# A change to a kernel

A Trainium2 kernel in Tile. Each change is traced through the code before it is run; then its result is given, and at the end why.

## The inputs

The reference program's inputs, by name, type and shape:

~~~text
x: float32 [4, 512, 512]
ctx_2048: float32 [4, 64, 512]
itok_Sx4_0_63: int32 [512, 4]
g_xattn: float32 [2]
g_ffn: float32 [2]
L0_xattn_desc_router: float32 [64, 512]
L0_xattn_W_q: float32 [512, 512]
L0_xattn_b_q: float32 [512]
L0_ffn_gate_w: float32 [32, 512]
L0_ffn_bias: float32 [32]
L0_ffn_w_gate: float32 [32, 256, 512]
L0_ffn_w_up: float32 [32, 256, 512]
L0_ffn_w_down: float32 [32, 512, 256]
L0_ffn_sg: float32 [256, 512]
L0_ffn_su: float32 [256, 512]
L0_ffn_sd: float32 [512, 256]
L1_ffn_router_w: float32 [8, 512]
L1_ffn_gate_w: float32 [8, 512, 352]
L1_ffn_up_w: float32 [8, 512, 352]
L1_ffn_down_w: float32 [8, 352, 512]
L1_ffn_s_gate_w: float32 [512, 704]
L1_ffn_s_gate_b: float32 [704]
L1_ffn_s_up_w: float32 [512, 704]
L1_ffn_s_up_b: float32 [704]
L1_ffn_s_down_w: float32 [704, 512]
L1_ffn_s_down_b: float32 [512]
~~~

## The kernel

This version passes the check below. Parts that the changes do not touch are left out, as marked.

~~~python
import math
from contextlib import ExitStack
import concourse.bass as bass
import concourse.tile as tile
from concourse import mybir
from concourse._compat import with_exitstack
from concourse.masks import make_identity
F32 = mybir.dt.float32
I32 = mybir.dt.int32
BF16 = mybir.dt.bfloat16
AF = mybir.ActivationFunctionType
ALU = mybir.AluOpType
AX = mybir.AxisListType
PSUM = bass.MemoryType.PSUM
DRAM = bass.MemoryType.DRAM
P = 128
B, S, D = 4, 512, 512
T = B * S
NT = T // P
TB = S // P
DC = D // P
N = 64
KSET = 4
HEADS = 16
HD = D // HEADS
E0, K0, I0, CAP = 32, 6, 256, 192
SCALE0 = 1.5
LIMIT0 = 10.0
HC = CAP - P
NT2 = 3 * E0 // 2
YS = 2 * CAP + 1
NS = E0 // 2 * YS
E1, I1 = 8, 352
NT4 = (2 * T + E1 * (P - 1)) // P
NTS = 2 * T // P + E1 // 2
ALL = 9
FETCH = [K0] * ALL + [5, 4, 3, 3, 3, 2, 2]
NROW = 9
ORDER = """
s*4 e3 s e3 s*2 e3 s e3 s*3 e2 s e3 k e2 e3 s*4 e3 s n0 e2 n0 s*2 e2 s n0 e3 t0 n0 t0 n0 s e2 s t0 s e2 t0 s*3 k s q
s e2 s*5 d0 a0 d0 e2 s a0 s a1 a0 s*5 d0 s*2 d0 s d0*2 a1 s*2 l0 n1 a0 n1*3 d0 t1*3 a0 d0 n1 t1 l0 a1 s l0 l1 a1 d1
a1 s a0 s a1 s n3*2 d1 l1 d1 s n3 s*2 d1 l1 t3 n3 s*2 d0 d1 d0 n3 s*2 t3 s*2 t3 s*2 r0 t3 d1 r0 s*3 n2*2 d1 n2 d3 t2
d1 d3 t2 d1 n2*2 t2*2 l3 l2 d2 r0 l3 l2 d1 d2 l3 d2 l2 d2 r1 p d2 r1 p d2 p r1 p d3*2 p*3 r1 d2 r0 d2 p d3 d2 p d2
d3 p d3 w d3*2 w d3 p
"""
FIRST_ORDER = """
j*4 z*2 c0*2 j*2 z c0 j b0 j c0 z c1*3 b0 c1 x0 z x1 j f0*2 j f1 f0 m0 f1*2 m0 m1 m0 m1 j m1 c2 n0 h0 c2*2 j c2
j h0 c2 b1 c2 h0 c2*2 t0*3 i0 t0 j n1 i1*2 x2 b1 i1 h1 t1*2 f2 t1*2 f2*2 g0*2 m2*5 r0 n2 r0 e1 r0 e1 r0 h2*3 e1
h2*5 t2*5 r0 t2*3 g1 e1 g1 r1 e1 r1*2 e0 r1 e0*2 e1*2 o e0 o*3 e0 o e1 o*2 e0 o e0 r1 e0
"""
NYK = 7
NAHEAD = 19
SUMS = """
3 7 0 4 8 3 7 0 4 8 3 7 0 4 8 3 7 0 4 12 8 0 12 4 8 8 0 4 12 7 15 11 1 7 3 11 3 11 15 1 13 13 13 9 9 5 1 9 9 1 5
5 9 5 5 1 5 1 6 2 10 6 6 6 2 6 14 2 2 2 14 10 10 2 10 6
"""
NW = 3
NW0 = 4
WROW = 2 * DC * I1
FROM = 43
IS = [2 * P + P // 2, 3 * P]
GROUPS = [[TB * b + g for b in range(B)] for g in range(TB)]
EARLY = 2
PLACE = {t: (g, j) for g, ts in enumerate(GROUPS) for j, t in enumerate(ts)}
EPS = 1e-5
BIG = 3.0e38
SENT = -3.3e38
HIT = 3.3e38
EXP = [1.000000032258689, 0.4999999419164143, 0.16666430800008777, 0.041668004726484326,
       0.008374195651311374, 0.0013843606757282282]
ATANH = [2.0000000079251326, 0.6666631453227477, 0.4002491838338203, 0.2796046659571802,
         0.28179035143824765]
@with_exitstack
def flamingo_gated(
    ctx: ExitStack,
    tc: tile.TileContext,
    x, xT, ctxs, kblk, vblk, itok, g_xattn, g_ffn,
    descT, w_q, b_q,
    gate0T, bias0, wgu0, wd0, wsgu0, wsd0,
    gate1T, wgu1, wd1, wsgu1a, wsgu1b, wsd1, sgb1, sub1, sdb1,
    out,
):
    nc = tc.nc
    V, A, G, PE = nc.vector, nc.scalar, nc.gpsimd, nc.tensor
    const = ctx.enter_context(tc.tile_pool(name="const", bufs=1))
    dram = ctx.enter_context(tc.tile_pool(name="dram", bufs=1, space=DRAM))
    sm = ctx.enter_context(tc.tile_pool(name="sm", bufs=2))
    work = ctx.enter_context(tc.tile_pool(name="work", bufs=2))
    ps_t = ctx.enter_context(tc.tile_pool(name="ps_t", bufs=2, space=PSUM))
    ps = ctx.enter_context(tc.tile_pool(name="ps", bufs=2, space=PSUM))
    h_dram = dram.tile([T, D + E0], F32, name="h_dram")
    y_dram = dram.tile([NS + P, D], F32, name="y_dram")
    cnt_dram = dram.tile([(NT + 1) * E0, P], F32, name="cnt_dram")
    h4_dram = dram.tile([T, D], F32, name="h4_dram")
    y4_dram = dram.tile([2 * T, D], F32, name="y4_dram")
    xs = [const.tile([P, D], F32, name=f"x{t}") for t in range(NT)]
    lnT = [const.tile([P, DC, S], F32, name=f"lnT{g}") for g in range(B)]
    descT_sb = const.tile([P, DC, N], F32, name="descT_sb")
    nc.sync.dma_start(out=descT_sb, in_=descT)
    wq_sb = []
    for ec in range(DC):
        wq = work.tile([P, D], F32, name=f"wq{ec}", tag="row", bufs=NROW)
        nc.sync.dma_start(out=wq, in_=w_q[ec * P : (ec + 1) * P, :])
        wq_sb.append(wq)
    bq_sb = const.tile([P, DC], F32, name="bq_sb")
    nc.sync.dma_start(out=bq_sb, in_=b_q)
    itok_sb = const.tile([P, TB, KSET], I32, name="itok_sb")
    nc.sync.dma_start(out=itok_sb, in_=itok.rearrange("(s p) k -> p s k", p=P))
    for h in range(2):
        nc.scalar.dma_start(out=lnT[h], in_=xT[h])
    gx = const.tile([P, 2], F32, name="gx")
    nc.scalar.dma_start(out=gx, in_=g_xattn.partition_broadcast(P))
    gf = const.tile([P, 2], F32, name="gf")
    nc.scalar.dma_start(out=gf, in_=g_ffn.partition_broadcast(P))
    ctx_sb = const.tile([P, B // 2, D], F32, name="ctx_sb")
    gate0_sb = const.tile([P, DC, E0], F32, name="gate0_sb")
    bias0_sb = const.tile([P, E0], F32, name="bias0_sb")
    gate1_sb = const.tile([P, DC, E1], F32, name="gate1_sb")
    for g in range(B):
        if g == 2:
            for h in range(2):
                nc.sync.dma_start(out=lnT[g + h], in_=xT[g + h])
        for t in GROUPS[g]:
            nc.sync.dma_start(out=xs[t], in_=x[t * P : (t + 1) * P, :])
        if g == 0:
            nc.sync.dma_start(out=ctx_sb, in_=ctxs.rearrange("(k r) n d -> (r n) k d", r=2))
        if g == 1:
            nc.sync.dma_start(out=gate0_sb, in_=gate0T)
            nc.sync.dma_start(out=bias0_sb, in_=bias0.partition_broadcast(P))
    nc.sync.dma_start(out=gate1_sb, in_=gate1T)
    A.activation(gx, gx, AF.Tanh)
    A.activation(gf, gf, AF.Tanh)
    ident = const.tile([P, P], F32, name="ident")
    make_identity(nc, ident)
    ones = const.tile([P, P], F32, name="ones")
    V.memset(ones, 1.0)
    tri = const.tile([P, P], F32, name="tri")
    G.affine_select(
        out=tri, in_=ones, compare_op=ALU.is_gt, fill=0.0, base=0,
        pattern=[[1, P]], channel_multiplier=-1,
    )
    inv_n = const.tile([P, P], F32, name="inv_n")
    V.memset(inv_n, 1.0 / N)
    tokid = const.tile([P, NT], I32, name="tokid")
    G.iota(tokid, pattern=[[P, NT]], base=0, channel_multiplier=1)
    tok1 = const.tile([P, NT], F32, name="tok1")
    G.tensor_scalar(tok1, tokid, 1.0, None, ALU.add)
    scope12 = ExitStack()
    sm12 = scope12.enter_context(tc.tile_pool(name="sm12", bufs=1))
    tri1 = sm12.tile([P, P], F32, name="tri1")
    G.tensor_tensor(tri1, tri, ident, ALU.add)
    ident2 = sm12.tile([P, N], F32, name="ident2")
    G.tensor_tensor(ident2, ident[:, :N], ident[:, N:], ALU.add)
    iota_i = sm12.tile([P, N], I32, name="iota_i")
    G.iota(iota_i, pattern=[[1, N]], base=0, channel_multiplier=0)
    iota_f = sm12.tile([P, N], F32, name="iota_f")
    G.tensor_copy(iota_f, iota_i)
    NQ = NT2 // 3
    slot_no = const.tile([P, NQ, 3], F32, name="slot_no")
# ... lines 160 to 164 left out
    odd = const.tile([P, NQ, 3], F32, name="odd")
# ... lines 166 to 168 left out
    expert_i = sm12.tile([P, NQ, 3], I32, name="expert_i")
    G.iota(expert_i, pattern=[[2, NQ], [0, 3]], base=0, channel_multiplier=0)
    expert = const.tile([P, NQ, 3], F32, name="expert")
    G.tensor_copy(expert, expert_i)
    G.tensor_tensor(expert, expert, odd, ALU.add)
    neg4e = const.tile([P, NQ, 3], F32, name="neg4e")
    G.tensor_scalar(neg4e, expert, -float(P // E0), None, ALU.mult)
    zrow_i = sm12.tile([P, NQ, 2], I32, name="zrow_i")
    G.iota(zrow_i, pattern=[[-YS, NQ], [-2 * CAP, 2]], base=NS, channel_multiplier=1)
    zrow = sm12.tile([P, NQ, 2], F32, name="zrow")
    G.tensor_copy(zrow, zrow_i)
    way = sm12.tile([P, NQ, 2], F32, name="way")
    G.memset(way, -1.0)
    G.memset(way[:, :, 1], 1.0)
    wall = const.tile([P, NW, WROW + 3 * D], F32, name="wall")
# ... lines 184 to 187 left out
    def rsqrt_near(y, w, a):
        q = w[1]
        V.tensor_scalar(y.bitcast(I32), a.bitcast(I32), -0.5, 1597463007.0, ALU.mult, ALU.add)
        V.tensor_tensor(w[0], y, y, ALU.mult)
        V.tensor_tensor(w[0], w[0], a, ALU.mult)
        V.tensor_scalar(q, w[0], 0.375, -1.25, ALU.mult, ALU.add)
        V.tensor_tensor(q, q, w[0], ALU.mult)
        V.scalar_tensor_tensor(y, q, 1.875, y, ALU.add, ALU.mult)
    def rsqrt(a, n, tag):
        y = sm.tile([P, n], F32, name=f"rs_{tag}", tag=f"rs_{n}")
        w = sm.tile([P, 2, n], F32, name=f"rw_{tag}", tag=f"rw_{n}")
        rsqrt_near(y, (w[:, 0], w[:, 1]), a)
        w = w[:, 0]
        V.tensor_tensor(w, y, y, ALU.mult)
        V.scalar_tensor_tensor(w, w, -0.5, a, ALU.mult, ALU.mult)
        V.scalar_tensor_tensor(y, w, 1.5, y, ALU.add, ALU.mult)
        return y
    def rsqrt_beside(a, n, tag, scale=1.0):
        y = sm.tile([P, n], F32, name=f"rs_{tag}", tag=f"rs_{n}")
        w = sm.tile([P, 2, n], F32, name=f"rw_{tag}", tag=f"rw_{n}")
# ... lines 208 to 220 left out
    def exp_parts(e, c, m, q):
        magic = 12582912.0
        V.tensor_scalar(c, c, -87.0, None, ALU.max)
        V.tensor_scalar(m, c, 1.4426950408889634, magic, ALU.mult, ALU.add)
        V.tensor_scalar(m, m, magic, None, ALU.subtract)
        V.scalar_tensor_tensor(c, m, -0.693359375, c, ALU.mult, ALU.add)
        V.scalar_tensor_tensor(c, m, 2.12194440e-4, c, ALU.mult, ALU.add)
        V.tensor_scalar(q, c, EXP[-1], None, ALU.mult)
        for a in EXP[-2::-1]:
            V.scalar_tensor_tensor(q, q, a, c, ALU.add, ALU.mult)
        V.tensor_scalar(c.bitcast(I32), m, 127.0, 8388608.0, ALU.add, ALU.mult)
        V.scalar_tensor_tensor(e, q, 1.0, c, ALU.add, ALU.mult)
    def exp_neg(e, a, n, tag):
        m = sm.tile([P, n], F32, name=f"em_{tag}", tag=f"em_{tag}")
        q = sm.tile([P, n], F32, name=f"eq_{tag}", tag=f"eq_{tag}")
        exp_parts(e, a, m, q)
    def transposed(dst, src, name, part=slice(0, P)):
        pt = ps_t.tile([P, DC, P], F32, name=name, tag="pt")
        for c in range(DC):
            PE.transpose(pt[:, c, :], src[:, c * P : (c + 1) * P], ident)
        A.copy(dst, pt[:, :, part])
    def top_picks(s, k, width, v8, rep, mr):
        n = s.shape[1]
        for j in range(n):
            V.max(out=v8[:, j, :], in_=s[:, j, :width])
        V.tensor_copy(rep[:, :, :k], v8[:, :, :k])
        for j in range(n):
            V.match_replace(
                out=mr[:, j, :], in_to_replace=rep[:, j, :], in_values=s[:, j, :], imm_value=HIT
            )
    before = ExitStack()
    ENG = mybir.EngineType
    before.enter_context(tc.manual_schedule(engines={ENG.PE, ENG.DVE, ENG.Activation, ENG.Pool}))
    inv_sqrt_d = 1.0 / math.sqrt(D)
    NP = 2 * TB
    def tiles2(p):
        return [GROUPS[2 * p + a][k] for k in range(B) for a in range(2)]
    zero = work.tile([P, D], F32, name="zero", tag="row", bufs=NROW)
    G.memset(zero, 0.0)
    full = sm12.tile([E0, P], F32, name="full")
# ... lines 261 to 264 left out
    chain = sm12.tile([P, 7, NP * E0], F32, name="chain")
    flat = chain.rearrange("p a n -> p (a n)")
    itok_f = sm12.tile([P, TB, KSET], F32, name="itok_f")
    G.tensor_copy(itok_f, itok_sb)
    mask, bm = chain[:, 0, :].rearrange("p (g n) -> p g n", n=N), sm12.tile([P, TB, N], F32, name="bm")
# ... lines 270 to 277 left out
    mT = sm12.tile([P, DC, N], F32, name="mT")
    lim = const.tile([P, 2], F32, name="lim")
    def means1():
        pm = ps.tile([P, D], F32, name="pm", tag="g")
# ... lines 282 to 287 left out
        pb = ps.tile([1, N], F32, name="pb", tag="u")
# ... lines 289 to 293 left out
        msum = sm12.tile([P, 1], F32, name="msum")
        mrow = work.tile([P, D], F32, name="mrow", tag="sg")
# ... lines 296 to 298 left out
        bq_desc = sm12.tile([1, N], F32, name="bq_desc")
        V.tensor_copy(bq_desc, pb)
        yield
        pmt = ps.tile([P, DC + 1, N], F32, name="pmt", tag="u")
# ... lines 303 to 319 left out
    s1 = sm12.tile([P, NP, N + 6], F32, name="s1")
    G.memset(s1[:, :, N:], SENT)
    v1, rep1 = [sm12.tile([P, NP, 8], F32, name=n) for n in ("v1", "rep1")]
    G.memset(rep1, SENT)
    PARTS = [[0], [1], [2, 3]]
    stats1, scores1, wa1, gates1, roots1 = {}, {}, {}, {}, {}
    def tiles1(u):
        return [t for g in PARTS[u] for t in GROUPS[g]]
    def look1(u):
        n = len(tiles1(u))
        s6 = sm12.tile([P, n, 6], F32, name=f"s61_{u}", tag=f"s61_{u}")
        mv = stats1[u] = sm12.tile([P, n, 2], F32, name=f"mv1_{u}", tag=f"mv1_{u}")
        for j, t in enumerate(tiles1(u)):
            V.bn_stats(s6[:, j, :], xs[t])
            V.bn_aggr(mv[:, j, :], s6[:, j, :])
            yield
    def root1(u):
        n = len(tiles1(u))
        va = sm12.tile([P, n], F32, name=f"va1_{u}", tag=f"va1_{u}")
        G.tensor_scalar(va, stats1[u][:, :, 1], EPS, None, ALU.add)
        roots1[u] = rsqrt_beside(va, n, f"a{u}", inv_sqrt_d)
        yield
    def score1(p):
        pss = ps.tile([P, S], F32, name=f"pss{p}", tag="g")
# ... lines 344 to 350 left out
        sT = work.tile([P, S], F32, name=f"sT{p}", tag="sg")
        A.copy(sT, pss)
        scores1[p] = ps_t.tile([P, B, 2 * N], F32, name=f"pst{p}", tag="pt")
# ... lines 354 to 356 left out
    def pick1(u):
        na = len(PARTS[u])
        n = B * na
        a = sm12.tile([P, 2, n], F32, name=f"a1_{u}", tag="a1", bufs=2)
# ... lines 361 to 364 left out
        sv = s.rearrange("p (a k) n -> p a k n", a=na)[:, :, :, :N]
        p, a0 = divmod(PARTS[u][0], 2)
        V.tensor_tensor(
            sv, scores1[p].rearrange("p k (a n) -> p a k n", n=N)[:, a0 : a0 + na],
            rs.rearrange("p (a k) -> p a k", a=na)[:, :, :, None].to_broadcast([P, na, B, N]), ALU.mult,
        )
# ... lines 371 to 382 left out
        wa = wa1[u] = sm12.tile([P, n, N], F32, name=f"wa{u}", tag=f"wa{n}")
# ... lines 384 to 388 left out
    norms2 = [sm12.tile([P, 5, NP], F32, name=f"n2_{p}") for p in range(2)]
    def mix1(u):
# ... lines 391 to 393 left out
        pw = ps_t.tile([P, na, 2, P], F32, name=f"pw{u}", tag="pt")
# ... lines 395 to 398 left out
        wT = work.tile([P, 2, 2, P], F32, name=f"wT{u}", tag="xnT", bufs=3)
        A.copy(wT[:, :na], pw)
        yield
        def sums(kk, a):
            for r in range(2):
                k = 2 * kk + r
                j, i = B * a + k, 2 * k + off + a
                t = tiles1(u)[j]
                po = ps.tile([P, D], F32, name=f"po1_{t}", tag="ou"[(kk * na + a) % 2])
                h = slice(r * N, (r + 1) * N)
                PE.matmul(po, lhsT=wT[h, a, kk, :], rhs=ctx_sb[h, kk, :], start=True, stop=True)
                V.scalar_tensor_tensor(
                    xs[t], po, gates1[u][:, j : j + 1], xs[t], ALU.mult, ALU.add, accum_out=a5[:, 4, i : i + 1]
                )
        def means(c):
            V.tensor_scalar(a5[:, 0, c], a5[:, 4, c], -1.0 / D, None, ALU.mult)
        def squares(i):
            t = tiles2(p)[i]
            sq = work.tile([P, S], F32, name=f"sq{t}", tag="sg")
            A.activation(sq, xs[t], AF.Square, bias=a5[:, 0, i : i + 1], accum_out=a5[:, 1, i : i + 1])
# ... lines 419 to 427 left out
    def cols(t):
        g, j = PLACE[t]
        return lnT[g][:, :, j * P : (j + 1) * P]
    def columns(u):
        off = PARTS[u][0] % 2
        return slice(0, NP) if len(PARTS[u]) == 2 else slice(off, NP, 2)
    scale2 = {}
    def norm2(u):
        n = len(tiles1(u))
        a5 = norms2[PARTS[u][0] // 2]
        nm, ss, va, nb, _ = [a5[:, j, columns(u)] for j in range(5)]
        G.tensor_scalar(va, ss, 1.0 / D, EPS, ALU.mult, ALU.add)
        rs = rsqrt_beside(va, n, f"b{u}")
        G.tensor_tensor(nb, nm, rs, ALU.mult)
        scale2[u] = rs, nb
        yield
    def order2(u):
        return tiles2(1) if len(PARTS[u]) == 2 else tiles1(u)
    hs = {}
    ways = {}
    def rows2_(u):
        rs, nb = scale2[u]
        for j, t in enumerate(order2(u)):
            h = hs[t] = work.tile([P, D], F32, name=f"h{t}", tag="row", bufs=NROW)
            if ways[u] == "A":
                A.activation(h, xs[t], AF.Identity, bias=nb[:, j : j + 1], scale=rs[:, j : j + 1])
            else:
                V.tensor_scalar(h, xs[t], rs[:, j : j + 1], nb[:, j : j + 1], ALU.mult, ALU.add)
            nc.sync.dma_start(out=h_dram[t * P : (t + 1) * P, :D], in_=h)
            yield
    def turn2(u):
        for t in order2(u):
            transposed(cols(t), hs.pop(t), f"pth{t}")
            yield
    class Way:
        def __init__(self, steps, where, key, value):
            self.steps, self.where, self.key, self.value = steps, where, key, value
        def __next__(self):
            self.where[self.key] = self.value
            return next(self.steps)
    lgs = {}
    def logits2(p):
        pl = ps.tile([P, S], F32, name=f"pl{p}", tag="u")
# ... lines 471 to 477 left out
        lT = work.tile([P, S], F32, name=f"lT{p}", tag="sg")
        A.copy(lT[: 2 * E0, :], pl[: 2 * E0, :])
        plt = ps_t.tile([P, B, 2 * E0], F32, name=f"plt{p}", tag="pt")
        for k in range(B):
            PE.transpose(plt[:, k, :], lT[: 2 * E0, k * P : (k + 1) * P], ident[: 2 * E0, : 2 * E0])
        lgs[p] = sm12.tile([P, NP * E0], F32, name=f"lg{p}", tag="lg", bufs=2)
        A.copy(lgs[p], plt.rearrange("p k e -> p (k e)"))
        yield
    s2 = sm12.tile([P, NP, E0 + 2], F32, name="s2")
    G.memset(s2[:, :, E0:], SENT)
    v2, rep2 = [sm12.tile([P, NP, 8], F32, name=n) for n in ("v2", "rep2")]
    G.memset(rep2, SENT)
    sel2 = sm12.tile([P, B, TB, E0], F32, name="sel2")
    rows2 = sm12.tile([P, B, TB, E0], F32, name="rows2")
    G.memset(rows2[:, :, 0, :], 0.0)
    def gate2(p):
# ... lines 494 to 529 left out
        r = sm12.tile([P, NP], F32, name=f"r2_{p}", tag="r2")
# ... lines 531 to 533 left out
        wts = sm12.tile([P, B, 2, E0], F32, name=f"wts{p}", tag="wts")
# ... lines 535 to 541 left out
    def load_w0(w, wgu_d, wd_d):
        wgu = wbuf0[w % NW0][:, : 2 * DC * I0].rearrange("p (c i) -> p c i", c=DC)
        wd = wbuf0[w % NW0][:, 2 * DC * I0 :].rearrange("p (c d) -> p c d", d=D)
        nc.sync.dma_start(out=wgu, in_=wgu_d)
        nc.sync.dma_start(out=wd, in_=wd_d)
        return wgu, wd
    adds = {}
    def shared0(g, wgu, wd):
        it = work.tile([P, I0 // P, S], F32, name=f"it0s_{g}", tag="it")
        for ic in range(I0 // P):
            pg = ps.tile([P, S], F32, name=f"pg0s_{g}_{ic}", tag="g")
            pu = ps.tile([P, S], F32, name=f"pu0s_{g}_{ic}", tag="u")
# ... lines 554 to 560 left out
            sg = work.tile([P, 512], F32, name=f"sg0s_{g}_{ic}", tag="sg")
# ... lines 562 to 565 left out
        for j, t in enumerate(GROUPS[g]):
            po = ps.tile([P, D], F32, name=f"po0s_{t}", tag="o")
# ... lines 568 to 580 left out
    def run(steps):
        for _ in steps:
            pass
    def filler():
        while True:
            pj = ps_t.tile([P, DC, P], F32, name="pj", tag="pt")
            for c in range(DC):
                PE.matmul(pj[:, c, :], lhsT=ones, rhs=ones, start=True, stop=True)
            yield
    def in_steps(order, does):
        does = does | {"j": filler()}
        for what in order.split():
            what, _, n = what.partition("*")
            for _ in range(int(n or 1)):
                next(does[what])
        for what, steps in does.items():
            assert what == "j" or next(steps, steps) is steps, what
    upto = sm12.tile([P, B + 1, E0], F32, name="upto")
    G.memset(upto[:, 0, :], 0.0)
    row_sum = sm12.tile([P, B, E0], F32, name="row_sum")
    look2 = const.tile([P, NT2], I32, name="look2")
    tok2 = const.tile([P, NT2], F32, name="tok2")
    slots2 = slot_no.rearrange("p q r -> p (q r)")
    get2 = const.tile([P, NT2], I32, name="get2")
    rows_of = const.tile([P, NT, 8], I32, name="rows_of")
# ... lines 606 to 609 left out
    def count2():
# ... lines 611 to 615 left out
        pcnt = ps.tile([P, B, P], F32, name="pcnt", tag="u")
# ... lines 617 to 619 left out
        ptot = ps.tile([P, NT, E0], F32, name="ptot", tag="g")
# ... lines 621 to 623 left out
        counts = work.tile([P, B, P], F32, name="counts", tag="row", bufs=NROW)
# ... lines 625 to 633 left out
        ppos = ps.tile([P, NT, E0], F32, name="ppos", tag="o")
# ... lines 635 to 638 left out
        in_tile = sm12.tile([P, 2, E0], F32, name="in_tile")
# ... lines 640 to 648 left out
        lookf = sm12.tile([P, NQ, 3], F32, name="lookf")
# ... lines 650 to 686 left out
    def views4(w):
        wgu = wbuf[w % NW][:, :WROW].rearrange("p (a c i) -> p a c i", a=2, c=DC)
        return wgu, wbuf[w % NW][:, WROW:].rearrange("p (c d) -> p c d", d=D)
    chunks = [(0, P), (P, P), (2 * P, I1 - 2 * P)]
    def views_s4(u, w):
        gu, d = wbuf[w % NW][:, : 2 * DC * IS[u]], wbuf[w % NW][:, 2 * DC * IS[u] :]
        return gu.rearrange("p (a c i) -> p a c i", a=2, c=DC), d[:, : (3 - u) * D].rearrange("p (c d) -> p c d", d=D)
    def load_shared4(u, w, queue=nc.sync):
        wgu, wd = views_s4(u, w)
        queue.dma_start(out=wgu, in_=(wsgu1a, wsgu1b)[u])
        queue.dma_start(out=wd[:, 0:2, :], in_=wsd1[u * IS[0] :, :][: 2 * P, :].rearrange("(c p) d -> p c d", p=P))
        if u == 0:
            for h in range(2):
                queue.dma_start(out=wd[h * N : (h + 1) * N, 2, :], in_=wsd1[2 * P : IS[0], :])
# ... lines 701 to 703 left out
    def parts0(i):
        q, r = divmod(i, 3)
        if r == 1:
            return [(slice(0, HC), 2 * q), (slice(HC, P), 2 * q + 1)]
        return [(slice(0, P), 2 * q + r // 2)]
    def weights0(e):
        weights[e] = load_w0(1 + e, wgu0[e], wd0[e])
    FIND = [range(i, i + 1) for i in range(4)] + [range(i, i + 4) for i in range(4, NT2, 4)]
    found = {}
    def find0(k):
        if k < 4:
            found[k] = work.tile([P, 1, P], F32, name=f"found{k}", tag="row", bufs=NROW)
        else:
            found[k] = work.tile([P, 4, P], F32, name=f"found{k}", tag="xn")
# ... lines 718 to 727 left out
    def count0(k):
        c, n, f = slice(FIND[k][0], FIND[k][-1] + 1), len(FIND[k]), found.pop(k)
        V.tensor_tensor(f[:, :n], f[:, :n], slots2[:, c, None].to_broadcast([P, n, P]), ALU.is_le)
        tok = tok2[:, c]
        ct = sm.tile([P, 4], F32, name=f"ct{k}", tag="ct")
        V.tensor_reduce(ct[:, :n], f[:, :n], AX.X, ALU.add)
        V.tensor_tensor(tok, tok, ct[:, :n], ALU.add)
        V.tensor_scalar(get2[:, c], tok, float(T - 1), None, ALU.min)
    def get0(i):
        rows0[i] = work.tile([P, D + E0], F32, name=f"xb{i}", tag="row", bufs=NROW)
        G.indirect_dma_start(
            out=rows0[i],
            out_offset=None,
            in_=h_dram[:, :],
            in_offset=bass.IndirectOffsetOnAxis(ap=get2[:, i : i + 1], axis=0),
            bounds_check=T - 1,
            oob_is_err=False,
        )
    xbTs = [lnT[q][:, :, : 3 * P] for q in range(2)]
    H0 = P + HC
    def in0(i):
        q, r = divmod(i, 3)
        xb = rows0.pop(i)
        transposed(xbTs[q % 2][:, :, r * P : (r + 1) * P], xb, f"ptb{i}")
        share[i] = sm.tile([P, 1], F32, name=f"share{i}", tag="share", bufs=8)
        for p_, e in parts0(i):
            V.tensor_copy(share[i][p_, :], xb[p_, D + e : D + e + 1])
    def up0(e):
        q, s_ = divmod(e, 2)
        x_ = xbTs[q % 2][:, :, s_ * H0 : (s_ + 1) * H0]
        two = [ps.tile([P, 2, H0], F32, name=f"{n}{e}", tag=n) for n in "gu"]
# ... lines 759 to 765 left out
        sg = work.tile([P, 2, H0], F32, name=f"sgb{e}", tag="sg")
        A.activation(sg, two[0], AF.Silu)
        its[e] = work.tile([P, 2, H0], F32, name=f"itb{e}", tag="it")
        V.tensor_tensor(its[e], two[1], sg, ALU.mult)
    def down0(i):
        po = ps.tile([P, D], F32, name=f"pob{i}", tag="o")
# ... lines 772 to 779 left out
        y = work.tile([P, D], F32, name=f"y{i}", tag="row", bufs=NROW)
        V.tensor_scalar(y, po, share.pop(i), None, ALU.mult)
        return y
    def mean3(b):
        pmn = ps.tile([P, D], F32, name=f"pmn{b}", tag="o")
        h = slice(b % 2 * N, (b % 2 + 1) * N)
        PE.matmul(pmn, lhsT=inv_n[h, :], rhs=ctx_sb[h, b // 2, :], start=True, stop=True)
        for t in range(b * TB, (b + 1) * TB):
            n = N if t % TB == TB - 1 else P
            V.scalar_tensor_tensor(xs[t][:n, :], pmn[:n, :], gx[:n, 1:2], xs[t][:n, :], ALU.mult, ALU.add)
# ... lines 790 to 802 left out
    k2 = sm12.tile([P, NT, 8], F32, name="k2")
# ... lines 804 to 806 left out
    some = [t for t in range(NT) if FETCH[t] < K0]
    over = sm12.tile([P, len(some)], F32, name="over")
    for j, t in enumerate(some):
        V.tensor_scalar(over[:, j : j + 1], k2[:, t, FETCH[t] : FETCH[t] + 1], 0.0, None, ALU.is_gt)
    beyond = const.tile([P, 1], I32, name="beyond")
# ... lines 812 to 823 left out
    def late(i, n):
        if i >= FROM:
            for _ in range(min(n, len(todo) - NASK + NAHEAD)):
                if len(coming) == NYK - 1:
                    add4()
                ask4(i)
    def after0(i):
# ... lines 831 to 852 left out
        if i == 17:
            pov = ps.tile([P, len(some)], F32, name="pov", tag="o")
            PE.matmul(pov, lhsT=ones, rhs=over, start=True, stop=True)
            n_over = sm12.tile([P, 1], F32, name="n_over")
# ... lines 857 to 882 left out
    c4 = ctx.enter_context(tc.tile_pool(name="c4", bufs=1))
    sm4 = ctx.enter_context(tc.tile_pool(name="sm4", bufs=2))
    scope3 = ExitStack()
    between = scope3.enter_context(tc.tile_pool(name="between", bufs=1))
    TURN = [0, 1, 3, 2]
    T2 = 2 * TB
    s4, mr4 = [[c4.tile([P, T2, E1 + 6], F32, name=f"{n}_{i}") for i in range(2)] for n in ("s4", "mr4")]
    v84, rep4 = [[c4.tile([P, T2, 8], F32, name=f"{n}_{i}") for i in range(2)] for n in ("v84", "rep4")]
    sel4 = [c4.tile([P, T2, E1], F32, name=f"sel4_{i}") for i in range(2)]
# ... lines 892 to 894 left out
    prior4 = c4.tile([P, NT + 1, E1], F32, name="prior4")
    G.memset(prior4[:, 0, :], 0.0)
    base_i = c4.tile([P, E1], I32, name="base_i")
    G.iota(base_i, pattern=[[-T, E1]], base=E1 * T, channel_multiplier=0)
    base4 = c4.tile([P, E1], F32, name="base4")
    G.tensor_copy(base4, base_i)
    block4 = c4.tile([P, NT, 2], F32, name="block4")
    block_i = c4.tile([P, NT, 2], I32, name="block_i")
# ... lines 903 to 910 left out
    share4 = c4.tile([P, NT, 2], F32, name="share4")
    past = c4.tile([P, NT4, E1 - 1], F32, name="past")
    neg_i = past.rearrange("p i e -> p (i e)")[:, :P].bitcast(I32)
    G.iota(neg_i, pattern=[[-1, P]], base=-1, channel_multiplier=0)
    neg_p = c4.tile([P, P], F32, name="neg_p")
    G.tensor_copy(neg_p, neg_i)
    cmask = c4.tile([P, N], F32, name="cmask")
# ... lines 918 to 922 left out
    gate1p = c4.tile([P, DC, 32], F32, name="gate1p")
    G.memset(gate1p, 0.0)
    G.tensor_copy(gate1p[:, :, :E1], gate1_sb)
    fold = c4.tile([P, E1], F32, name="fold")
# ... lines 927 to 929 left out
    tile_i = c4.tile([P, NT4], I32, name="tile_i")
# ... lines 931 to 935 left out
    tile_f, tile_r, same = [c4.tile([P, NT4], F32, name=n) for n in ("tile_f", "tile_r", "same")]
# ... lines 937 to 939 left out
    part_f = c4.tile([P, 1], F32, name="part_f")
    G.tensor_copy(part_f, tokid[:, 0:1])
    stats4 = [c4.tile([P, 3, TB], F32, name=f"st4_{g}") for g in range(B)]
    def look4(t):
        g, j = PLACE[t]
        V.tensor_scalar(stats4[g][:, 1, j : j + 1], stats4[g][:, 0, j : j + 1], -1.0 / D, None, ALU.mult)
        sq = work.tile([P, D], F32, name=f"sq4_{t}", tag="xn")
        A.activation(
            sq, xs[t], AF.Square, bias=stats4[g][:, 1, j : j + 1], accum_out=stats4[g][:, 2, j : j + 1]
        )
    def fetch(t, k, pool, tag, bufs, rows=NS + P):
        yk = pool.tile([P, D], F32, name=f"yk{t}_{k}", tag=tag, bufs=bufs)
        G.indirect_dma_start(
            out=yk,
            out_offset=None,
            in_=y_dram[:rows, :],
            in_offset=bass.IndirectOffsetOnAxis(ap=rows_of[:, t, k : k + 1], axis=0),
            bounds_check=rows - 1,
            oob_is_err=False,
        )
        return yk
    def open_after(i):
        q, r = divmod(i, 3)
        return 2 * (NQ - 1 - q) + (2, 1, 0)[r]
# ... lines 964 to 968 left out
    NASK = len(todo)
    def ask4(i):
        if todo and (i == NT2 - 1 or len(todo) > NASK - NAHEAD):
            t, k = todo.pop(0)
            rows = NS + P
            assert i == NT2 - 1 or t < ALL and ready[k] <= i
            if t < ALL:
                q, r = divmod(ready[k], 3)
                rows = q * YS + (P, 2 * P + 1, YS)[r]
            coming.append((t, k, fetch(t, k, between, "yk", NYK, rows)))
    def add4():
        t, k, yk = coming.pop(0)
        g, j = PLACE[t]
        if k < FETCH[t] - 1:
            V.tensor_tensor(xs[t], xs[t], yk, ALU.add)
        else:
            V.scalar_tensor_tensor(
                xs[t], xs[t], 1.0, yk, ALU.mult, ALU.add, accum_out=stats4[g][:, 0, j : j + 1]
            )
            look4(t)
    def sums4():
        while coming:
            add4()
            ask4(NT2 - 1)
            yield
    def scales4(g, tag):
        a = sm4.tile([P, 2, TB], F32, name=f"va4_{tag}", tag="va4", bufs=3)
        V.tensor_scalar(a[:, 0, :], stats4[g][:, 2, :], 1.0 / D, EPS, ALU.mult, ALU.add)
        rs = rsqrt(a[:, 0, :], TB, f"ln4_{tag}")
        V.tensor_tensor(a[:, 1, :], stats4[g][:, 1, :], rs, ALU.mult)
        return rs, a[:, 1, :]
    rows4n = {}
    def norm4(g):
        rs, nb = scales4(g, f"d{g}")
        for j, t in enumerate(GROUPS[g]):
            yield
            rows4n[t] = work.tile([P, D], F32, name=f"xn4_{t}", tag="row", bufs=NROW)
            A.activation(rows4n[t], xs[t], AF.Identity, bias=nb[:, j : j + 1], scale=rs[:, j : j + 1])
            nc.sync.dma_start(out=h4_dram[t * P : (t + 1) * P, :], in_=rows4n[t])
        yield
    def turn_in4(g):
        for t in GROUPS[g]:
            transposed(cols(t), rows4n.pop(t), f"pt4_{t}")
            yield
    def logits4(g):
        pl = ps.tile([P, S], F32, name=f"pl4_{g}", tag="u")
        for c in range(DC):
            PE.matmul(pl[32 * c : 32 * c + 32, :], lhsT=gate1p[:, c, :], rhs=lnT[g][:, c, :], start=True, stop=True)
        lT = work.tile([P, S], F32, name=f"lT4_{g}", tag="xn")
        A.copy(lT, pl)
        yield
        pl = ps_t.tile([P, TB, E1], F32, name=f"plt4_{g}", tag="pt")
# ... lines 1021 to 1037 left out
    def places4(i):
        pos = ps.tile([P, T2, E1], F32, name=f"pos4_{i}", tag="u")
        PE.matmul(pos, lhsT=tri, rhs=sel4[i], start=True, stop=False)
        PE.matmul(pos, lhsT=ones, rhs=prior4[:, i * T2 : (i + 1) * T2, :], start=False, stop=True)
        return pos
    keys4, k84, column4, hots = {}, {}, {}, {}
    def route4(i):
# ... lines 1045 to 1055 left out
        col = column4[i] = c4.tile([P, T2, 2], F32, name=f"col4_{i}")
        row = c4.tile([P, T2, 2], F32, name=f"row4_{i}")
# ... lines 1058 to 1061 left out
        yield
        assert not todo
        row = row.rearrange("p t k -> p (t k)")
        hots[i] = []
        for j in range(2):
            hot = between.tile([P, 8, P], BF16, name=f"hot{i}_{j}", tag="yk", bufs=NYK)
            V.tensor_tensor(
                hot, neg_p[:, None, :].to_broadcast([P, 8, P]),
                row[:, 8 * j : 8 * j + 8, None].to_broadcast([P, 8, P]), ALU.is_equal,
            )
            hots[i].append(hot)
            yield
    def shares4(i):
        s, v8, sel, key, k8 = s4[i], v84[i], sel4[i], keys4[i], k84[i]
        p = sm4.tile([P, T2, E1], F32, name=f"p4_{i}", tag="p4", bufs=1)
        a = sm4.tile([P, T2, E1], F32, name=f"a4_{i}", tag="a4", bufs=1)
        V.tensor_tensor(a, s[:, :, :E1], v8[:, :, 0:1].to_broadcast([P, T2, E1]), ALU.subtract)
        exp_neg(p.rearrange("p t e -> p (t e)"), a.rearrange("p t e -> p (t e)"), T2 * E1, "d")
        yield
        V.tensor_tensor(p, p, sel, ALU.mult)
        r = sm4.tile([P, T2], F32, name=f"r4_{i}", tag="r4")
        V.tensor_reduce(r, p, AX.X, ALU.add)
        V.reciprocal(r, r)
        V.tensor_scalar(r, r, gf[:, 1:2], None, ALU.mult)
        V.tensor_tensor(p, p, r[:, :, None].to_broadcast([P, T2, E1]), ALU.mult)
        yield
        for k in range(2):
            V.tensor_tensor(a, key, k8[:, :, k : k + 1].to_broadcast([P, T2, E1]), ALU.is_equal)
            V.tensor_tensor(a, a, p, ALU.mult)
            V.tensor_reduce(share4[:, i * T2 : (i + 1) * T2, k], a, AX.X, ALU.add)
        yield
    gb_sb = c4.tile([P, 2, 3], F32, name="gb_sb")
    ub_sb = c4.tile([P, 2, 3], F32, name="ub_sb")
    nc.sync.dma_start(out=gb_sb, in_=sgb1)
    nc.sync.dma_start(out=ub_sb, in_=sub1)
    def keys3(b, queue=nc.sync):
        if b < 2:
            kb = between.tile([P, DC, 4, N], F32, name=f"kb{b}", tag="kb", bufs=2)
            vb = between.tile([P, HEADS // 2, 2, HD], F32, name=f"vb{b}", tag="vb", bufs=2)
        else:
            w = wbuf0[0][:, b % 2 * W0 // 2 :][:, : W0 // 2]
            kb = w[:, : DC * 4 * N].rearrange("p (c h n) -> p c h n", h=4, n=N)
            vb = w[:, DC * 4 * N :].rearrange("p (g h d) -> p g h d", h=2, d=HD)
        queue.dma_start(out=kb, in_=kblk[b])
        queue.dma_start(out=vb, in_=vblk[b])
        return kb, vb
    spare = [lnT[3], wbuf0[2][:, : DC * S].rearrange("p (c s) -> p c s", s=S)]
    pairs3 = [(2 * pair, 2 * pair + 1) for pair in range(2)]
    kv3 = {b: keys3(b) for b in pairs3[0]}
    for q in range(FROM // 3, NQ):
        pair0(q)
    after0(NT2 - 1)
    loop.close()
    by_hand.close()
    with tc.If(nc.values_load(beyond[0:1, :], min_val=0, max_val=P * NT) > 0):
        for t in some:
            for k in range(FETCH[t], K0):
                V.tensor_tensor(xs[t], xs[t], fetch(t, k, work, "row", NROW), ALU.add)
    by_hand.enter_context(tc.manual_schedule(engines={ENG.PE, ENG.DVE}))
    last = c4.tile([P, 1], F32, name="last")
    V.tensor_copy(last, xs[NT - 1][:, 0:1])
    cneg = c4.tile([P, N], F32, name="cneg")
    V.tensor_scalar(cneg, cmask, 1.0, 10000.0, ALU.subtract, ALU.mult)
    inv_sqrt_hd = 1.0 / math.sqrt(HD)
    queries = []
    def query3():
        rs, nb = scales4(B - 1, "q")
        for j, t in enumerate(GROUPS[B - 1]):
            q = work.tile([P, D], F32, name=f"q{t}", tag="row", bufs=NROW)
            A.activation(q, xs[t], AF.Identity, bias=nb[:, j : j + 1], scale=rs[:, j : j + 1])
            queries.append(q)
    def stage3(pair):
        bs = pairs3[pair]
        last = GROUPS[B - 1][2 * pair : 2 * pair + 2]
        qs = queries[2 * pair : 2 * pair + 2]
        qT2 = work.tile([P, 2, DC, N], F32, name=f"qT{pair}", tag="xnT", bufs=3)
        qTs = [qT2[:, j] for j in range(2)]
        for qT, q, t in zip(qTs, qs, last):
            transposed(qT, q, f"ptq{t}", part=slice(P - N, P))
        yield
        at_, aT_ = [spare[pair][:, c : c + 2, :] for c in (0, 2)]
        at = at_.rearrange("p c (h k) -> p (c h) k", k=N)
        aT = aT_.rearrange("p c (r m) -> p (c r) m", m=P)
        pqs = []
        kbs, vbs = zip(*[kv3[b] for b in bs])
        for half in range(2):
            pq = ps.tile([P, 8, N], F32, name=f"pq{pair}_{half}", tag="gu"[half])
            for j, b in enumerate(bs):
                for cc in range(2):
                    c = 2 * half + cc
                    PE.matmul(
                        pq[j * N : (j + 1) * N, 4 * cc : 4 * cc + 4, :],
                        lhsT=qTs[j][:, c, :], rhs=kbs[j][:, c, :, :], start=True, stop=True,
                    )
            pqs.append(pq)
        yield
        for half, pq in enumerate(pqs):
            V.scalar_tensor_tensor(
                at[:, 8 * half : 8 * half + 8, :], pq, inv_sqrt_hd,
                cmask[:, None, :].to_broadcast([P, 8, N]), ALU.mult, ALU.mult,
            )
        V.tensor_tensor(at, at, cneg[:, None, :].to_broadcast([P, HEADS, N]), ALU.add)
        mx = sm.tile([P, HEADS], F32, name=f"mx{pair}", tag="mx")
        V.tensor_reduce(mx, at, AX.X, ALU.max)
        V.tensor_tensor(at, at, mx[:, :, None].to_broadcast([P, HEADS, N]), ALU.subtract)
        A.activation(at, at, AF.Exp)
        yield
        V.tensor_reduce(mx, at, AX.X, ALU.add)
        V.reciprocal(mx, mx)
        V.tensor_tensor(at, at, mx[:, :, None].to_broadcast([P, HEADS, N]), ALU.mult)
        yield
        for half in range(2):
            pt = ps_t.tile([P, 4, P], F32, name=f"pta{pair}_{half}", tag="pt")
            for r in range(4):
                h0 = 8 * half + 2 * r
                PE.transpose(pt[:, r, :], at[:, h0 : h0 + 2, :].rearrange("p h k -> p (h k)"), ident)
            A.copy(aT[:, 4 * half : 4 * half + 4, :], pt)
        pas = []
        for j, b in enumerate(bs):
            pa = ps.tile([P, D], F32, name=f"pa{b}", tag="o")
            for r in range(HEADS // 2):
                PE.matmul(
                    pa[N:P, r * 2 * HD : (r + 1) * 2 * HD],
                    lhsT=aT[:, r, j * N : (j + 1) * N], rhs=vbs[j][:, r, :, :], start=True, stop=True,
                )
            pas.append(pa)
        yield
        for t, pa in zip(last, pas):
            g, j = PLACE[t]
            V.scalar_tensor_tensor(
                xs[t][N:, :], pa[N:, :], gx[N:, 1:2], xs[t][N:, :], ALU.mult, ALU.add,
                accum_out=stats4[g][N:, 0, j : j + 1],
            )
            look4(t)
        yield
    def shared4(u, w, g, wd2=None):
        wgu, wd = views_s4(u, w)
        it = work.tile([P, 3, S], F32, name=f"it1_{u}_{g}", tag="it")
        for ic in range(3):
            pg = ps.tile([P, S], F32, name=f"pg1_{u}_{g}_{ic}", tag="g")
            pu = ps.tile([P, S], F32, name=f"pu1_{u}_{g}_{ic}", tag="u")
            parts = [(slice(0, P), slice(0, S))]
            if u == 0 and ic == 2:
                parts = [(slice(h * N, (h + 1) * N), slice(h * S // 2, (h + 1) * S // 2)) for h in range(2)]
            n = S // len(parts)
            i = slice(ic * P, min(ic * P + P, IS[u]))
            for a, p_ in enumerate((pg, pu)):
                for c in range(DC):
                    for m, k in parts:
                        PE.matmul(
                            p_[m, :n], lhsT=wgu[:, a, c, i], rhs=lnT[g][:, c, k], start=(c == 0), stop=(c == DC - 1)
                        )
            yield
            sg = work.tile([P, S], F32, name=f"sg1_{u}_{g}_{ic}", tag="sg")
            A.activation(sg[:, :n], pg[:, :n], AF.Silu, bias=gb_sb[:, u, ic : ic + 1])
            V.scalar_tensor_tensor(
                it[:, ic, :n], pu[:, :n], ub_sb[:, u, ic : ic + 1], sg[:, :n], ALU.add, ALU.mult
            )
            yield
        for j in range(TB // 2):
            two = (j, j + TB // 2)
            pos = [ps.tile([P, D], F32, name=f"po1_{u}_{g}_{k}", tag="o") for k in two]
            for po, k in zip(pos, two):
                last = 2 if u == 0 else 3
                for ic in range(last):
                    PE.matmul(
                        po, lhsT=it[:, ic, k * P : (k + 1) * P], rhs=wd[:, ic, :] if ic < 2 else wd2,
                        start=(ic == 0), stop=(ic == 2),
                    )
            if u == 0:
                for h, po in enumerate(pos):
                    h = slice(h * N, (h + 1) * N)
                    PE.matmul(po, lhsT=it[h, 2, j * P : (j + 1) * P], rhs=wd[h, 2, :], start=False, stop=True)
            for po, k in zip(pos, two):
                t = GROUPS[g][k]
                V.scalar_tensor_tensor(xs[t], po, gf[:, 1:2], xs[t], ALU.mult, ALU.add)
                if u == 1:
                    nc.sync.dma_start(out=out[t * P : (t + 1) * P, :], in_=xs[t])
                yield
    def gather(out_, src, idx, n):
        G.indirect_dma_start(
            out=out_,
            out_offset=None,
            in_=src[:, :],
            in_offset=bass.IndirectOffsetOnAxis(ap=idx, axis=0),
            bounds_check=n - 1,
            oob_is_err=False,
        )
    at4 = [W4 + 1 + i if i < NTS else W5 + 1 + (i - NTS) % 2 for i in range(NT4)]
    wrow, gat4, put4 = [c4.tile([P, NT4], I32, name=n) for n in ("wrow", "gat4", "put4")]
    used = c4.tile([P, 1], I32, name="used")
    def weights_up4(i):
        gather(views4(at4[i])[0].rearrange("p a c i -> p (a c i)"), wgu1, wrow[:, i : i + 1], E1 * P)
    def weights_down4(i):
        gather(views4(at4[i])[1].rearrange("p c d -> p (c d)"), wd1, wrow[:, i : i + 1], E1 * P)
    def weights4(i):
        weights_up4(i)
        weights_down4(i)
    def plan4():
        total4 = ps.tile([P, E1], F32, name="total4", tag="o")
        PE.matmul(total4, lhsT=ones, rhs=prior4[:, NT, :], start=True, stop=True)
        yield
        magic = 12582912.0
        ntl = c4.tile([P, E1], F32, name="ntl")
        first = [c4.tile([P, 4 + E1], F32, name=f"first{n}") for n in range(2)]
        a, b = [v[:, 4:] for v in first]
        for v in first:
            V.memset(v[:, :5], 0.0)
        V.tensor_scalar(ntl, total4, 1.0 / P, 0.5 - 1.0 / (2 * P), ALU.mult, ALU.add)
        V.tensor_scalar(ntl, ntl, magic, magic, ALU.add, ALU.subtract)
        V.tensor_tensor(a[:, 1:], ntl[:, : E1 - 1], first[0][:, 4:5].to_broadcast([P, E1 - 1]), ALU.add)
# ... lines 1273 to 1277 left out
        eid, column = [c4.tile([P, NT4], F32, name=n) for n in ("eid", "column")]
# ... lines 1279 to 1287 left out
        less = c4.tile([P, E1], F32, name="less")
# ... lines 1289 to 1294 left out
        for j in range(4):
            i, n = j // 2, slice(j % 2 * TB, (j % 2 + 1) * TB)
            if j < 2:
                at = between.tile([P, 2, 2 * TB, NT4], BF16, name=f"at4_{j}", tag="yk", bufs=NYK)
            else:
                at = work.tile([P, 2, 2 * TB, NT4], BF16, name=f"at4_{j}", tag="row", bufs=NROW)
# ... lines 1301 to 1314 left out
        pslot = ps.tile([P, 2, NT4], F32, name="pslot", tag="u")
# ... lines 1316 to 1321 left out
        slot = tile_r
# ... lines 1323 to 1335 left out
    def logs(g):
        lg = logits4(g)
        next(lg)
        yield
        take = next(lg)
        yield
        take()
        yield
    def loads():
        load_shared4(0, W4, A)
        yield
        kv3.update({b: keys3(b, A) for b in pairs3[1]})
        yield
    def first_weights():
        for i in range(NW - 1):
            weights4(i)
            yield
    def query():
        query3()
        yield
# ... lines 1356 to 1363 left out
    d4 = ctx.enter_context(tc.tile_pool(name="d4", bufs=1))
    wd2 = d4.tile([P, D], F32, name="wd2")
    nc.sync.dma_start(out=wd2, in_=wsd1[IS[0] + 2 * P :, :])
    db = d4.tile([P, D], F32, name="db")
# ... lines 1368 to 1370 left out
    def rows4(i):
        xrs[i] = work.tile([P, D], F32, name=f"xr{i}", tag="row", bufs=NROW)
        gather(xrs[i], h4_dram, gat4[:, i : i + 1], T)
    def in4(i):
        xrTs[i] = work.tile([P, DC, P], F32, name=f"xrT{i}", tag="xnT", bufs=3)
        x32 = work.tile([P, DC, B4, 32], F32, name=f"x32_{i}", tag="row", bufs=NROW)
        A.copy(x32, xrs.pop(i).rearrange("p (r c d) -> p c r d", r=B4, c=DC))
        transposed(xrTs[i], x32.rearrange("p c r d -> p (c r d)"), f"ptr{i}")
    def pair_rows4(i):
        rp = d4.tile([P, 2, D], F32, name=f"rp{i}", tag="rp", bufs=3)
        for j in range(2):
            gather(rp[:, j, :], h4_dram, gat4[:, i + j : i + j + 1], T)
        q = d4.tile([P, 2, B4, P], F32, name=f"q{i}", tag="q", bufs=2)
        for a in range(B4):
            for r in range(DC):
                nc.sync.dma_start(
                    out=q[32 * r : 32 * r + 32, :, a, :], in_=rp[32 * a : 32 * a + 32, :, r * P : (r + 1) * P]
                )
        for j in range(2):
            xqs[i + j] = q[:, j]
    def in4_blocks(i):
        xrTs[i] = work.tile([P, DC, P], F32, name=f"xrT{i}", tag="xnT", bufs=3)
        V.transpose(
            out=xrTs[i].rearrange("p c (a t) -> p a c t", a=B4),
            in_=xqs.pop(i).rearrange("p a (c t) -> p a c t", t=32),
        )
    def up4(i):
        (wgu, _), xbT = views4(at4[i]), xrTs.pop(i)
        pg = ps.tile([P, I1], F32, name=f"pgr{i}", tag="g")
        pu = ps.tile([P, I1], F32, name=f"pur{i}", tag="u")
        for a, p_ in enumerate((pg, pu)):
            for c in range(DC):
                PE.matmul(p_, lhsT=xbT[:, c, :], rhs=wgu[:, a, c, :], start=(c == 0), stop=(c == DC - 1))
        sg = work.tile([P, 512], F32, name=f"sgr{i}", tag="sg")
        A.activation(sg[:, :I1], pg, AF.Silu)
        V.tensor_tensor(sg[:, :I1], pu, sg[:, :I1], ALU.mult)
        sgs[i] = sg
    def turn4(i, tag="it"):
        pt = ps_t.tile([P, 3, P], F32, name=f"pti{i}", tag="pt")
        it = work.tile([P, 3, P], F32, name=f"itr{i}", tag=tag)
        sg = sgs.pop(i)
        for ic, (i0, ni) in enumerate(chunks):
            PE.transpose(pt[:ni, ic, :], sg[:, i0 : i0 + ni], ident)
        A.copy(it[:, 0:2, :], pt[:, 0:2, :])
        A.copy(it[: I1 - 2 * P, 2, :], pt[: I1 - 2 * P, 2, :])
        its[i] = it
    def down4(i):
        (_, wd), it = views4(at4[i]), its.pop(i)
        po = ps.tile([P, D], F32, name=f"por{i}", tag="o")
        for ic, (i0, ni) in enumerate(chunks):
            PE.matmul(po, lhsT=it[:ni, ic, :], rhs=wd[:ni, ic, :], start=(ic == 0), stop=(ic == 2))
        yr = work.tile([P, D], F32, name=f"yr{i}", tag="row", bufs=NROW)
# ... lines 1423 to 1433 left out
    after = [shared4(1, W5, g, wd2) for g in range(B)]
    shares = [shares4(i) for i in range(2)]
    BYPE = 4
# ... lines 1437 to 1481 left out
    for t in [t for ts in GROUPS for t in ts]:
        g, j = PLACE[t]
        n = TURN.index(g) * TB + j
        for k in range(2):
            yr = work.tile([P, D], F32, name=f"y4_{t}_{k}", tag="row", bufs=NROW)
# ... lines 1487 to 1492 left out
    def k_major(w):
        w = np.asarray(w)
        *lead, k, m = w.shape
        w = w.reshape(*lead, k // P, P, m)
        return np.ascontiguousarray(np.moveaxis(w, -3, -2))
    def by_32(w):
        w = np.asarray(w)
        *lead, k, m = w.shape
        w = w.reshape(*lead, P // 32, k // P, 32, m)
        return np.ascontiguousarray(np.moveaxis(w, -3, -2).reshape(*lead, P, k // P, m))
    def t(w):
        return np.swapaxes(np.asarray(w), -1, -2)
    def beside(g, u):
        return np.concatenate([t(g), t(u)], axis=-1)
    def by_chunk(v):
        v = np.asarray(v)
        v = np.concatenate([v[: IS[0]], v[IS[0] - P // 2 :]])
        return np.ascontiguousarray(v.reshape(2, 3, P).transpose(2, 0, 1))
    def shared1(part):
        return np.stack([k_major(np.asarray(i[f"L1_ffn_s_{n}_w"])[:, part]) for n in ("gate", "up")], axis=1)
# ... lines 1513 to 1554 left out
def kernel(**inputs):
# ... lines 1556 to 1559 left out
    for name, a in _host_layout(inputs).items():
        arrays[f"in_{name}_dram"] = a
        args.append(
            nc.dram_tensor(f"in_{name}_dram", a.shape, mybir.dt.from_np(a.dtype), kind="ExternalInput").ap()
        )
    args.append(nc.dram_tensor("out_0_dram", (T, D), F32, kind="ExternalOutput").ap())
# ... lines 1566 to 1570 left out
~~~

## The check

Each version is built for the chip and then run in the instruction-level simulator with its race detector on. The run must end, and the outputs must be finite and agree with the reference within bounds. A version can fail by a data race, a semaphore race, a deadlock, NaN or inf, wrong values, a read of memory that it has not written, or a refusal by the build. The simulator fills memory that was never written with NaN and refuses most reads of bytes that still belong to an earlier tile. Tile gives a tile its slot at its first write; tiles of one tag take their slots in the order in which the code first writes them, while other ready work may be reordered; a deadlock over slots is found when the kernel is built.

## Change 1, to the kernel above

~~~diff
--- before.py
+++ after.py
@@ -38,10 +38,10 @@
 NROW = 9
 ORDER = """
 s*4 e3 s e3 s*2 e3 s e3 s*3 e2 s e3 k e2 e3 s*4 e3 s n0 e2 n0 s*2 e2 s n0 e3 t0 n0 t0 n0 s e2 s t0 s e2 t0 s*3 k s q
-s e2 s*5 d0 a0 d0 e2 s a0 s a1 a0 s*5 d0 s*2 d0 s d0*2 a1 s*2 l0 n1 a0 n1*3 d0 t1*3 a0 d0 n1 t1 l0 a1 s l0 l1 a1 d1
-a1 s a0 s a1 s n3*2 d1 l1 d1 s n3 s*2 d1 l1 t3 n3 s*2 d0 d1 d0 n3 s*2 t3 s*2 t3 s*2 r0 t3 d1 r0 s*3 n2*2 d1 n2 d3 t2
-d1 d3 t2 d1 n2*2 t2*2 l3 l2 d2 r0 l3 l2 d1 d2 l3 d2 l2 d2 r1 p d2 r1 p d2 p r1 p d3*2 p*3 r1 d2 r0 d2 p d3 d2 p d2
-d3 p d3 w d3*2 w d3 p
+s e2 s*5 d0 a0 d0 e2 s a0 s a1 a0 d0 d0 a0 s*2 a0 d0 s*3 d0 a1 s*5 l0 n1 n1*3 d0 t1*3 a0 d0 n1 t1 l0 a1*2 s l0 l1 a1
+d1 a1 s a0 s a1 s n3*2 d1 l1 d1 s n3 s*2 d1 l1 t3 n3 s*2 d0 d1 d0 n3 s*2 t3 s*2 t3 s*2 r0 t3 d1 r0 s*3 n2*2 d1 n2 d3
+t2 d1 d3 t2 d1 n2*2 t2*2 l3 l2 d2 r0 l3 l2 d1 d2 l3 d2 l2 d2 r1 p d2 r1 p d2 p r1 p d3*2 p*3 r1 d2 r0 d2 p d3 d2 p
+d2 d3 p d3 w d3*2 w d3 p
 """
 FIRST_ORDER = """
 j*4 z*2 c0*2 j*2 z c0 j b0 j c0 z c1*3 b0 c1 x0 z x1 j f0*2 j f1 f0 m0 f1*2 m0 m1 m0 m1 j m1 c2 n0 h0 c2*2 j c2
@@ -1164,6 +1164,7 @@
         mx = sm.tile([P, HEADS], F32, name=f"mx{pair}", tag="mx")
         V.tensor_reduce(mx, at, AX.X, ALU.max)
         V.tensor_tensor(at, at, mx[:, :, None].to_broadcast([P, HEADS, N]), ALU.subtract)
+        yield
         A.activation(at, at, AF.Exp)
         yield
         V.tensor_reduce(mx, at, AX.X, ALU.add)
~~~

### Trace

1. Hunk 1 rewrites lines 2 to 5 of `ORDER`. It moves `s`, `d0`, `a0` and `a1` tokens and rewraps the text. The buffers concerned include PSUM tags `g`, `u`, `o`, `pt`, SBUF tags `yk`, `xn`, `row`, `sg`, `it`, `mx`, and the `xs`, `stats4` tiles. Hunk 2 adds a `yield` in `stage3` between the max-subtraction and `A.activation(at, at, AF.Exp)`. It touches `at` in `spare[pair]` and `mx`.

2. Does each generator still end exactly? `assert what == "j" or next(steps, steps) is steps` demands it. `stage3` yielded after the q transposes, the scores, Exp, normalisation, `pas` and the final add, which is 6. It now yields 7 times. Old `a0`: five tokens in line 2 plus one in line 3 give 6, so `a0`/`a1` drive `stage3`. New `a0`: 1, 2, 3, then `d0 d0 a0` 4, `s*2 a0` 5, `t1*3 a0` 6, `s a0` 7. New `a1`: 1, `d0 a1` 2, `a1*2` 4, `l1 a1` 5, `d1 a1` 6, `s a1` 7. Both match.

3. Do the other counts hold? Old line 2 `s`: 1+5+1+1+5+2+1+2+1 = 19. New: 1+5+1+1+2+3+5+1 = 19. `d0` old: 1+1+1+1+2+1+1 = 8; new: 1+1+2+1+1+1+1 = 8. Two more in the next line give 10, equal to `shared4`'s 3*2 + 4. `n1` is 1+3+1 = 5 in both, `l0` 3, `t1` 4, `e2` 2. The `d1` that ended line 2 now opens line 3. After that the token sequence is the same, only wrapped differently.

4. Could `n1` read `stats4[1]` before its sums exist? Between the third `a0` and the first `n1` the old order has 5+2+1+2 = 10 `s` steps. The new one has 2+3+5 = 10. Each `s` performs `add4()` then `ask4(NT2 - 1)`, so the same tiles have been summed at `n1`, and `scales4` sees the same accumulators.

5. PSUM tags `g` and `u`, two slots each. `a0` step 2 takes one of each, and step 3 reads both (`at[...], pq`). Next, `d0` step 3 takes a pair and step 4 consumes it; step 5 takes a pair, `s*3`, and step 6 consumes it. Then `a1` step 2 takes a pair, held until `a1` step 3. `l0` step 1 takes another `u`, released by `A.copy(lT, pl)`. At most two stand at once, and no release lies behind a PE instruction that needs the slot.

6. Tag `o`, two slots. `d0` step 7 writes two `pos` and drains the first. `a0` step 6 then writes two `pa`, and the second waits for the drain in `d0` step 8. Is that a cycle on the fixed PE and DVE orders? `a0` step 6 contains only PE and ACT work, so DVE goes straight on to `d0` step 8, whose `po` matmuls precede in the PE order. No cycle.

7. Later, `a1` step 6 wants both `o` slots, held by pair 0's `pas` until `a0` step 7. On DVE only one `s` separates them, and it needs a gathered `yk`, not later PE work. The `a0` final add reads `pas` written earlier on PE. `d1` step 1 precedes and touches only `g`/`u`. The wait therefore resolves.

8. The new gap around Exp. DVE writes `at`, ACT rewrites it in place, then DVE runs `V.tensor_reduce(mx, at, AX.X, ALU.add)`. Dependencies follow the tile accesses, so the trace order subtract, Exp, reduce stands. Between `a0` steps 3 and 5 run `d0` 3 and 4 and two `s`. These name `lnT[0]`, `it`, `sg`, `xs` and `stats4`, not `lnT[3]`. Between `a1` 3 and 4 nothing runs. Between `a1` 4 and 5 run `s l0 l1`, reading `lnT[0]` and `lnT[1]`, not `spare[1]`.

9. `mx` has two slots and two tiles, one per pair, so holding it across an extra step blocks nothing. `xn`: `look4`'s `sq` is finished by its own ACT instruction. `lT4_0` lives from `l0` 1 to its matmuls at `l0` 2, with no `s` between. `row`: the queries are read at `a0` 1 and `a1` 1, whose places do not move. `yk`: asks and adds keep their own order.

10. Does the earlier `a0` step 5 stall DVE forever? It needs Exp, which needs `a0` step 3 on DVE, already earlier. `d0` step 4's Silu needs PE matmuls of step 3, also earlier.

11. The `in_steps(ORDER, ...)` call is in omitted lines, as are parts of `route4` and `plan4`. Their tokens keep their relative places. The riskiest access is `pa` against the `o` slots, closed by the absence of DVE work in `a0` step 6 before `d0` step 8. No fault was found; the forecast is that the version passes.

Verdict before the run: it passes the check (chance of passing: 91 in 100).

### Result

The version passed the check.

## Why change 1 passed

A near version deadlocked:

~~~text
DeadlockException: Deadlock detected!
Tile po1_0_0_0_4011 (needed by I-4013, InstMatmult from kernel.py::1228) is waiting for a slot of tag 'o' of pool 'ps' (bufs=2); all of that tag's slots are held by pa0_3942, pa1_3951.
Tile yk6_4_4132 (needed by I-4135, InstDMACopy from kernel.py::952) is waiting for a slot of tag 'yk' of pool 'between' (bufs=7); all of that tag's slots are held by yk10_0_3926, yk2_0_3921, yk2_1_4061, yk6_0_3903, yk6_1_3961, yk6_2_3969, yk6_3_3977.
If the tiles on a line above must be live at the same time, raise bufs= for their tag or give some of them another tag.
  line 1567, in kernel: with tile.TileContext(nc) as tc:
~~~

From that version to this one:

~~~diff
--- before.py
+++ after.py
@@ -39,8 +39,8 @@
 ORDER = """
 s*4 e3 s e3 s*2 e3 s e3 s*3 e2 s e3 k e2 e3 s*4 e3 s n0 e2 n0 s*2 e2 s n0 e3 t0 n0 t0 n0 s e2 s t0 s e2 t0 s*3 k s q
-s e2 s*5 d0 a0 d0 e2 s a0 s a1 a0 d0 d0 a0 s*2 a0 d0 s*3 d0 a1 s*2 a0 s*3 l0 n1 n1*3 d0 t1*3 d0 n1 t1 l0 a1*2 s l0
-l1 a1 d1 a1 s a0 s a1 s n3*2 d1 l1 d1 s n3 s*2 d1 l1 t3 n3 s*2 d0 d1 d0 n3 s*2 t3 s*2 t3 s*2 r0 t3 d1 r0 s*3 n2*2 d1
-n2 d3 t2 d1 d3 t2 d1 n2*2 t2*2 l3 l2 d2 r0 l3 l2 d1 d2 l3 d2 l2 d2 r1 p d2 r1 p d2 p r1 p d3*2 p*3 r1 d2 r0 d2 p d3
-d2 p d2 d3 p d3 w d3*2 w d3 p
+s e2 s*5 d0 a0 d0 e2 s a0 s a1 a0 d0 d0 a0 s*2 a0 d0 s*3 d0 a1 s*5 l0 n1 n1*3 d0 t1*3 a0 d0 n1 t1 l0 a1*2 s l0 l1 a1
+d1 a1 s a0 s a1 s n3*2 d1 l1 d1 s n3 s*2 d1 l1 t3 n3 s*2 d0 d1 d0 n3 s*2 t3 s*2 t3 s*2 r0 t3 d1 r0 s*3 n2*2 d1 n2 d3
+t2 d1 d3 t2 d1 n2*2 t2*2 l3 l2 d2 r0 l3 l2 d1 d2 l3 d2 l2 d2 r1 p d2 r1 p d2 p r1 p d3*2 p*3 r1 d2 r0 d2 p d3 d2 p
+d2 d3 p d3 w d3*2 w d3 p
 """
 FIRST_ORDER = """
~~~

Tag `o` has two slots, and two users each claim both at once: `shared4` with its `pos`, and `stage3` with its `pas`. PE and DVE run in the hand-written order, so a holder's DVE reader must not stand behind DVE work that waits for those slots.

In this version line 2 reads `n1*3 d0 t1*3 a0 d0`. The seventh `d0` writes both `pos` and drains one. The sixth `a0` writes `pa0` and `pa1`, and the eighth `d0` drains the second `pos`. On DVE both drains precede the final add of the seventh `a0`, and the sixth `a0` has no DVE work. No other `o` user is seen in the printed code before the sixth `a1`, which also has no DVE work. The passing kernel kept the same text, where that `a0` was the fifth of six.

The near version put the sixth `a0` after `a1 s*2`, ahead of the seventh `d0`. Its message says `po1_0_0_0_4011` waits for `o`, held by `pa0_3942` and `pa1_3951`. The seventh `d0`'s DVE add waits for that matmul, while the add that frees the `pa` tiles is the later seventh `a0`. The full `yk` tag likely follows from the stalled DVE adds. The rule comes from the code's bufs and manual schedule, confirmed by the message.

On a chip. No chip run of this version is shown, and a pass in the simulator leaves that open.

The trace in hindsight. The forecast was right. Step 6 decided it: `d0` step 7 before `a0` step 6, and no DVE work between that and `d0` step 8. Step 7 closed the matching case for `a1`.

Step 8 is false in one place: "`s l0 l1`, reading `lnT[0]` and `lnT[1]`". That `l0` is the third of three, which in `logs` is `take()`; the `lnT[0]` matmuls ran at the first `l0`. The conclusion about `spare[1]` is not harmed by what is printed.

The other counts recompute: 7 `a0`, 7 `a1`, 19 `s`, 8 plus 2 `d0`. The token mapping in steps 2 and 11, and the matmuls at `l0` 2 in step 9, rest on left-out lines. The pass settles the doubts over step counts and slot cycles in the build.

To carry over. When a hand-written step order on PE and DVE is changed, follow each shared PSUM tag: every tile holding a slot needs its DVE reader ahead of any DVE work that depends on the next tile wanting that slot.
